# A change to a kernel

A Trainium2 kernel in Tile for eight cores. Each change is traced through the code before it is run; then its result is given, and at the end why.

## The inputs

From the reference program:

~~~python
kernel_name = 'mk_perceiver_d1_seqx_r4_3a2d67'
~~~

The reference program's inputs, by name, type and shape, before any split over the cores:

~~~text
x: bfloat16 [64, 64, 256]
ctx_1024: bfloat16 [64, 256, 256]
L0_xattn_Wq: bfloat16 [256, 256]
L0_xattn_bq: bfloat16 [256]
L0_xattn_Wk: bfloat16 [256, 256]
L0_xattn_bk: bfloat16 [256]
L0_xattn_Wv: bfloat16 [256, 256]
L0_xattn_bv: bfloat16 [256]
L0_xattn_Wo: bfloat16 [256, 256]
L0_xattn_bo: bfloat16 [256]
L0_attn_w_qkv: bfloat16 [256, 768]
L0_attn_b_qkv: bfloat16 [768]
L0_attn_w_out: bfloat16 [256, 256]
L0_attn_b_out: bfloat16 [256]
L0_ffn_w_gate: bfloat16 [1024, 256]
L0_ffn_w_up: bfloat16 [1024, 256]
L0_ffn_w_down: bfloat16 [256, 1024]
~~~

## The kernel

This version passes the check below.

~~~python
from concourse import mybir, bass
import concourse.tile as tile
from concourse.masks import make_identity
BF = mybir.dt.bfloat16
F16 = mybir.dt.float16
F32 = mybir.dt.float32
AF = mybir.ActivationFunctionType
OP = mybir.AluOpType
AX = mybir.AxisListType
PSUM = bass.MemoryType.PSUM
MAGIC = 1536.0
NEG = -1.0e38
EPS = 1e-5
CORES = [list(range(8))]
def input_shard_spec():
    a = ("core_a", "core_b", "hbm")
    return {
        "x": (a, None, None),
        "ctx_1024": (a, None, None),
        "L0_ffn_w_gate": (a, None),
        "L0_ffn_w_up": (a, None),
        "L0_ffn_w_down": (None, a),
    }
def kernel(tc, ins, outs):
    nc = tc.nc
    with (
        tc.tile_pool(name="cst", bufs=1) as cst,
        tc.tile_pool(name="big", bufs=1) as big,
        tc.tile_pool(name="wk", bufs=2) as wk,
        tc.tile_pool(name="psS", bufs=2, space=PSUM) as psS,
        tc.tile_pool(name="psA", bufs=2, space=PSUM) as psA,
        tc.tile_pool(name="psC", bufs=2, space=PSUM) as psC,
    ):
        nc.scalar.preload_act_table_set("exp_and_others")
        x_sb = cst.tile([128, 4, 256], BF, name="x_sb")
        ctx = cst.tile([128, 16, 256], BF, name="ctx")
        wnat = cst.tile([128, 4, 2, 256], BF, name="wnat")
        wqkv = cst.tile([128, 2, 768], BF, name="wqkv")
        wout = cst.tile([128, 2, 256], BF, name="wout")
        brow = cst.tile([12, 128], BF, name="brow")
        bo_b = cst.tile([128, 2, 256], BF, name="bo_b")
        wgu = cst.tile([128, 2, 256], BF, name="wgu")
        wdn = cst.tile([128, 2, 128], BF, name="wdn")
        def rows(ap):
            return ap.rearrange("(c p) f -> p c f", p=128)
        cv = rows(ins["ctx_1024"][:, :, :].rearrange("b t f -> (b t) f"))
        xv = rows(ins["x"][:, :, :].rearrange("b t f -> (b t) f"))
        ld = nc.sync.dma_start
        def ldw(i):
            n = ["Wq", "Wk", "Wv", "Wo"][i]
            ld(out=wnat[:, i], in_=rows(ins["L0_xattn_" + n][:, :]))
        def ldc(g):
            ld(out=ctx[:, 4 * g : 4 * g + 4], in_=cv[:, 4 * g : 4 * g + 4])
        ld(out=x_sb[:], in_=xv)
        ldc(0)
        ldw(1)
        ldw(0)
        ldw(2)
        for i, (n, k) in enumerate([("L0_xattn_bq", 2), ("L0_xattn_bk", 2), ("L0_xattn_bv", 2), ("L0_attn_b_qkv", 6)]):
            ld(out=brow[2 * i : 2 * i + k, :], in_=ins[n][:].rearrange("(c p) -> c p", p=128))
        ldc(1)
        ld(out=wgu[:, 0], in_=ins["L0_ffn_w_gate"][:, :])
        ld(out=wgu[:, 1], in_=ins["L0_ffn_w_up"][:, :])
        ld(out=wdn[:], in_=rows(ins["L0_ffn_w_down"][:, :]))
        ldc(2)
        ldw(3)
        for i, n in enumerate(["L0_xattn_bo", "L0_attn_b_out"]):
            ld(out=bo_b[:, i], in_=ins[n][:].unsqueeze(0).to_broadcast([128, 256]))
        ldc(3)
        ld(out=wqkv[:], in_=rows(ins["L0_attn_w_qkv"][:, :]))
        ld(out=wout[:], in_=rows(ins["L0_attn_w_out"][:, :]))
        ident = cst.tile([128, 128], BF, name="ident")
        make_identity(nc, ident[:])
        ident16 = cst.tile([128, 128], F16, name="ident16")
        nc.vector.tensor_copy(ident16[:], ident[:])
        ones = cst.tile([128, 128], F32, name="ones")
        nc.vector.memset(ones[:], 1.0)
        mask8 = cst.tile([128, 8], F32, name="mask8")
        nc.vector.tensor_reduce(mask8[:], ident[:].rearrange("p (h e) -> p h e", e=16), axis=AX.X, op=OP.add)
        mask4 = cst.tile([128, 4], F32, name="mask4")
        nc.vector.tensor_tensor(mask4[:], mask8[:, 0:4], mask8[:, 4:8], op=OP.add)
        cneg = cst.tile([128, 8, 64], BF, name="cneg")
        nc.gpsimd.memset(cneg[:], 0.0)
        for hf in range(2):
            nc.gpsimd.affine_select(
                out=cneg[64 * hf : 64 * hf + 64],
                in_=cneg[64 * hf : 64 * hf + 64],
                compare_op=OP.is_ge,
                fill=NEG,
                base=0,
                pattern=[[0, 8], [1, 64]],
                channel_multiplier=-1,
            )
        mhalf = cst.tile([128, 4], F32, name="mhalf")
        nc.vector.memset(mhalf[:], -0.5)
        vaug = big.tile([128, 16, 16, 17], BF, name="vaug")
        nc.gpsimd.memset(vaug[:, :, :, 16:17], 1.0)
        vaug2 = big.tile([128, 4, 16, 17], BF, name="vaug2")
        nc.gpsimd.memset(vaug2[:, :, :, 16:17], 1.0)
        def ln_stats(src, n, nm):
            st = wk.tile([128, n, 6], F32, name="st" + nm)
            mv = wk.tile([128, n, 2], F32, name="mv" + nm)
            ve = wk.tile([128, n], F32, name="ve" + nm)
            rs = wk.tile([128, n], F32, name="rs" + nm)
            for i in range(n):
                nc.vector.bn_stats(st[:, i], src[:, i])
            for i in range(n):
                nc.vector.bn_aggr(mv[:, i], st[:, i])
            nc.vector.tensor_scalar(ve[:], mv[:, :, 1], EPS, None, op0=OP.add)
            nc.gpsimd.tensor_tensor(rs[:], ve[:], mhalf[:, 0:n], op=OP.pow)
            return mv, rs
        def ln_T(src, n, dst, nm, pool, eng):
            mv, rs = ln_stats(src, n, nm)
            nb = wk.tile([128, n], F32, name="nb" + nm)
            nc.vector.scalar_tensor_tensor(nb[:], mv[:, :, 0], -1.0, rs[:], op0=OP.mult, op1=OP.mult)
            xn = wk.tile([128, n, 256], BF, name="xn" + nm)
            for i in range(n):
                eng[i % len(eng)].tensor_scalar(
                    xn[:, i], src[:, i], rs[:, i : i + 1], nb[:, i : i + 1], op0=OP.mult, op1=OP.add
                )
            pt = pool.tile([128, 2, n * 128], BF, name="pt" + nm, tag="m")
            for i in range(n):
                for c in range(2):
                    nc.tensor.transpose(pt[:, c, i * 128 : i * 128 + 128], xn[:, i, c * 128 : c * 128 + 128], ident[:])
            nc.vector.tensor_copy(dst, pt[:])
        wT = cst.tile([128, 4, 2, 256], BF, name="wT")
        def weight_T(i, eng):
            pt = psA.tile([128, 2, 256], BF, name="ptw", tag="m")
            for ic in range(2):
                for oc in range(2):
                    nc.tensor.transpose(
                        pt[:, ic, oc * 128 : oc * 128 + 128], wnat[:, i, oc, ic * 128 : ic * 128 + 128], ident[:]
                    )
            if eng is nc.scalar:
                nc.scalar.copy(wT[:, i], pt[:])
            else:
                eng.tensor_copy(wT[:, i], pt[:])
        bias = cst.tile([128, 12], F32, name="bias")
        BQ, BK, BV, BQ2, BK2, BV2 = 0, 2, 4, 6, 8, 10
        xnT = big.tile([128, 2, 512], BF, name="xnT")
        qT = big.tile([128, 2, 512], BF, name="qT")
        qbd = big.tile([128, 4, 2, 4, 128], BF, name="qbd")
        kT = big.tile([128, 2, 2048], BF, name="kT")
        rec_all = big.tile([128, 16, 8], F32, name="rec_all")
        xb = big.tile([128, 4, 256], F32, name="xb")
        x1 = big.tile([128, 4, 256], F32, name="x1")
        x1b = big.tile([128, 4, 256], F32, name="x1b")
        x2 = big.tile([128, 4, 256], F32, name="x2")
        mine = big.tile([128, 4, 256], BF, name="mine")
        def q_blocks(eng, dst, QT):
            for h in range(4):
                eng.tensor_scalar(dst[:, :, h], QT, mask4[:, h : h + 1], 1.0, op0=OP.mult, op1=OP.mult)
        def prologue():
            ln_T(x_sb, 4, xnT[:], "a", psC, [nc.vector, nc.gpsimd])
            weight_T(0, nc.scalar)
            weight_T(1, nc.vector)
            weight_T(2, nc.scalar)
            pb = psC.tile([128, 12], BF, name="pb", tag="m")
            nc.tensor.transpose(pb[:], brow[:], ident[0:12, 0:12])
            nc.vector.tensor_copy(bias[:], pb[:])
        def q_proj():
            for hg in range(2):
                pq = psC.tile([128, 512], F32, name="pq", tag="m")
                for ic in range(2):
                    nc.tensor.matmul(
                        pq[:], wT[:, 0, ic, hg * 128 : hg * 128 + 128], xnT[:, ic], start=ic == 0, stop=ic == 1
                    )
                if hg == 0:
                    nc.vector.tensor_scalar(qT[:, hg], pq[:], bias[:, BQ + hg : BQ + hg + 1], None, op0=OP.add)
                else:
                    nc.scalar.activation(qT[:, hg], pq[:], AF.Identity, bias=bias[:, BQ + hg : BQ + hg + 1])
            for g in range(4):
                q_blocks(nc.vector if g == 0 else nc.gpsimd, qbd[:, g], qT[:, :, g * 128 : g * 128 + 128])
                if g == 1:
                    for g2 in range(4):
                        nc.gpsimd.tensor_tensor(xb[:, g2], x_sb[:, g2], bo_b[:, 0], op=OP.add)
        def normalize(v, slot, nm):
            on = wk.tile([128, 2, 8, 16], BF, name="on" + nm)
            nc.vector.reciprocal(rec_all[:, slot : slot + 2], v[:, :, :, 16])
            nc.vector.tensor_tensor(
                on[:],
                v[:, :, :, 0:16],
                rec_all[:, slot : slot + 2].unsqueeze(3).to_broadcast([128, 2, 8, 16]),
                op=OP.mult,
            )
            return on
        def out_T(on, bcol, nm):
            pt = psC.tile([128, 2, 128], BF, name="po" + nm, tag="m")
            for b in range(2):
                nc.tensor.transpose(pt[:, b], on[:, b].rearrange("p i e -> p (i e)"), ident[:])
            oT = wk.tile([128, 2, 128], BF, name="oT" + nm)
            for hg in range(2):
                o_, i_ = oT[:, hg].rearrange("p (b q) -> p b q", b=2), pt[:, :, hg * 64 : hg * 64 + 64]
                bc = bias[:, bcol + hg : bcol + hg + 1]
                if hg == 0:
                    nc.vector.tensor_scalar(o_, i_, bc, None, op0=OP.add)
                else:
                    nc.scalar.activation(o_, i_, AF.Identity, bias=bc)
            return oT
        eS = {}
        def xa(g):
            cT = wk.tile([128, 2, 512], BF, name="cT")
            pt = psA.tile([128, 2, 512], BF, name="ptc", tag="m")
            for c in range(4):
                for ic in range(2):
                    nc.tensor.transpose(
                        pt[:, ic, c * 128 : c * 128 + 128], ctx[:, 4 * g + c, ic * 128 : ic * 128 + 128], ident[:]
                    )
            nc.vector.tensor_copy(cT[:], pt[:])
            for hg in range(2):
                pk = psA.tile([128, 512], F32, name="pk", tag="m")
                for ic in range(2):
                    nc.tensor.matmul(
                        pk[:], wT[:, 1, ic, hg * 128 : hg * 128 + 128], cT[:, ic], start=ic == 0, stop=ic == 1
                    )
                nc.vector.tensor_scalar(
                    kT[:, hg, g * 512 : g * 512 + 512], pk[:], bias[:, BK + hg : BK + hg + 1], None, op0=OP.add
                )
            for b in range(2):
                pv = psA.tile([128, 2, 256], F32, name="pv", tag="m")
                for kc in range(2):
                    for ic in range(2):
                        nc.tensor.matmul(
                            pv[:, kc],
                            cT[:, ic, (2 * b + kc) * 128 : (2 * b + kc) * 128 + 128],
                            wT[:, 2, ic],
                            start=ic == 0,
                            stop=ic == 1,
                        )
                c0 = 4 * g + 2 * b
                nc.scalar.copy(vaug[:, c0 : c0 + 2, :, 0:16], pv[:].rearrange("p k (h e) -> p k h e", e=16))
        def xs(g):
            for b in range(2):
                bb = 2 * g + b
                for kc in range(2):
                    s = psS.tile([128, 2, 2, 4, 64], F32, name="s", tag="S")
                    for hg in range(2):
                        for j in range(2):
                            nc.tensor.matmul(
                                s[:, j, hg],
                                kT[64 * j : 64 * j + 64, hg, bb * 256 + kc * 128 : bb * 256 + kc * 128 + 128],
                                qbd[64 * j : 64 * j + 64, g, hg, :, b * 64 : b * 64 + 64],
                                start=True,
                                stop=True,
                            )
                    e = wk.tile([128, 2, 2, 4, 64], BF, name="e", tag="e", bufs=8)
                    nc.scalar.activation(e[:], s[:], AF.Exp, scale=0.25)
                    eS[bb, kc] = e
        def xc(g):
            po = psC.tile([128, 2, 8, 17], F32, name="po", tag="m")
            for b in range(2):
                bb = 2 * g + b
                for i in range(8):
                    for hg in range(2):
                        for kc in range(2):
                            nc.tensor.matmul(
                                po[64 * hg : 64 * hg + 64, b, i],
                                eS[bb, kc][:, i // 4, hg, i % 4],
                                vaug[:, 2 * bb + kc, 8 * hg + i],
                                start=kc == 0,
                                stop=kc == 1,
                            )
            on = normalize(po, 2 * g, "x")
            oT = out_T(on, BV, "x")
            pw = psC.tile([128, 256], F32, name="pw", tag="m")
            for hg in range(2):
                nc.tensor.matmul(pw[:], oT[:, hg], wT[:, 3, hg], start=hg == 0, stop=hg == 1)
            nc.vector.tensor_tensor(x1[:, g], pw[:], xb[:, g], op=OP.add)
            nc.gpsimd.tensor_tensor(x1b[:, g], x1[:, g], bo_b[:, 1], op=OP.add)
        st2 = {}
        def sa(hf):
            yT = wk.tile([128, 2, 256], BF, name="yT")
            ln_T(x1[:, 2 * hf : 2 * hf + 2], 2, yT[:], "b", psC, [nc.gpsimd])
            q2 = wk.tile([128, 2, 256], BF, name="q2")
            k2 = wk.tile([128, 2, 256], BF, name="k2")
            qb2 = wk.tile([128, 2, 2, 4, 128], BF, name="qb2")
            for dst, f0, bc in ((k2, 2, BK2), (q2, 0, BQ2)):
                p = psC.tile([128, 2, 256], F32, name="pqk", tag="m")
                for hg in range(2):
                    f = f0 + hg
                    for ic in range(2):
                        nc.tensor.matmul(
                            p[:, hg], wqkv[:, ic, f * 128 : f * 128 + 128], yT[:, ic], start=ic == 0, stop=ic == 1
                        )
                for hg in range(2):
                    b_ = bias[:, bc + hg : bc + hg + 1]
                    if f0 == 0:
                        nc.vector.tensor_scalar(dst[:, hg], p[:, hg], b_, None, op0=OP.add)
                    else:
                        nc.scalar.activation(dst[:, hg], p[:, hg], AF.Identity, bias=b_)
            for g in range(2):
                q_blocks(nc.gpsimd if hf == 0 else nc.vector, qb2[:, g], q2[:, :, g * 128 : g * 128 + 128])
            for g in range(2):
                pv = psC.tile([128, 256], F32, name="pv2", tag="m")
                for ic in range(2):
                    nc.tensor.matmul(
                        pv[:], yT[:, ic, g * 128 : g * 128 + 128], wqkv[:, ic, 512:768], start=ic == 0, stop=ic == 1
                    )
                nc.scalar.copy(vaug2[:, 2 * hf + g, :, 0:16], pv[:].rearrange("p (h e) -> p h e", e=16))
            st2[hf] = (k2, qb2)
        def ss(hf, g):
            k2, qb2 = st2[hf]
            s = psS.tile([128, 2, 2, 4, 64], F32, name="s2", tag="S")
            for j in range(2):
                nc.tensor.matmul(
                    s[:, j].rearrange("p g h q -> p (g h q)"), ident[:], cneg[:].rearrange("p h q -> p (h q)"),
                    start=True, stop=False, skip_group_check=True,
                )
            for hg in range(2):
                for j in range(2):
                    for b in range(2):
                        nc.tensor.matmul(
                            s[64 * b : 64 * b + 64, j, hg],
                            k2[64 * j : 64 * j + 64, hg, g * 128 + b * 64 : g * 128 + b * 64 + 64],
                            qb2[64 * j : 64 * j + 64, g, hg, :, b * 64 : b * 64 + 64],
                            start=False,
                            stop=True,
                            skip_group_check=True,
                        )
            e = wk.tile([128, 2, 2, 4, 64], BF, name="e2", tag="e", bufs=8)
            nc.scalar.activation(e[:], s[:], AF.Exp, scale=0.25)
            st2[hf, g] = e
        def sc(hf, g):
            e = st2[hf, g]
            t = 2 * hf + g
            po = psS.tile([128, 2, 512], F32, name="po2", tag="S")
            pov = po[:, :, 0:136].rearrange("p b (i e) -> p b i e", e=17)
            for i in range(8):
                for b in range(2):
                    for hg in range(2):
                        nc.tensor.matmul(
                            pov[64 * hg : 64 * hg + 64, b, i],
                            e[64 * b : 64 * b + 64, i // 4, hg, i % 4],
                            vaug2[64 * b : 64 * b + 64, t, 8 * hg + i],
                            start=True,
                            stop=True,
                        )
            on = normalize(pov, 8 + 2 * t, "s")
            oT = out_T(on, BV2, "s")
            pw = psC.tile([128, 256], F32, name="pw2", tag="m")
            for hg in range(2):
                nc.tensor.matmul(pw[:], oT[:, hg], wout[:, hg], start=hg == 0, stop=hg == 1)
            nc.vector.tensor_tensor(x2[:, t], pw[:], x1b[:, t], op=OP.add)
        wmean = cst.tile([128, 4], F32, name="wmean")
        wall = big.tile([128, 8, 6, 128], BF, name="wall")
        wv3 = [wgu[:, 0], wgu[:, 1], wdn[:].rearrange("p c f -> p (c f)")]
        wparts = cst.tile([128, 8, 4], F32, name="wparts")
        def wx1():
            wsum = cst.tile([128, 4], F32, name="wsum")
            nc.vector.memset(wsum[:], 0.0)
            for i, v in enumerate(wv3):
                nc.vector.tensor_reduce(wsum[:, i : i + 1], v, axis=AX.X, op=OP.add, apply_absolute_value=True)
            psum_w = psC.tile([128, 4], F32, name="psum_w", tag="m")
            nc.tensor.matmul(psum_w[:], ones[:], wsum[:], start=True, stop=True)
            wpart = cst.tile([128, 4], F32, name="wpart")
            nc.vector.tensor_copy(wpart[:], psum_w[:])
            with tc.collective(replica_groups=CORES, shared_outs=[wparts[:]], sems=1) as cc:
                (r0,) = cc.sems
                inc = cc.remote_dma_broadcast_einops(wparts[:], wpart[:], remote_sem=r0, repeat="R p c -> S p R c")
                cc.wait_inc(r0, inc, acquire=[wparts[:]])
        def wx2():
            winv = cst.tile([128, 4], F32, name="winv")
            nc.vector.tensor_reduce(wmean[:], wparts[:].rearrange("p r c -> p c r"), axis=AX.X, op=OP.add)
            nc.vector.tensor_scalar(wmean[:], wmean[:], 1.0 / 262144.0, EPS, op0=OP.mult, op1=OP.max)
            nc.vector.reciprocal(winv[:], wmean[:])
            tern = cst.tile([128, 6, 128], BF, name="tern")
            tpos = cst.tile([128, 6, 128], BF, name="tpos")
            tneg = cst.tile([128, 6, 128], BF, name="tneg")
            for i, v in enumerate(wv3):
                for t, thr, op in ((tpos, 0.5, OP.is_gt), (tneg, -0.5, OP.is_lt)):
                    nc.vector.tensor_scalar(
                        t[:, 2 * i : 2 * i + 2].rearrange("p c f -> p (c f)"),
                        v,
                        winv[:, i : i + 1],
                        thr,
                        op0=OP.mult,
                        op1=op,
                    )
            nc.gpsimd.tensor_tensor(tern[:], tpos[:], tneg[:], op=OP.subtract)
            pt6 = psC.tile([128, 6, 128], BF, name="pt6", tag="m")
            for k in range(6):
                nc.tensor.transpose(pt6[:, k], tern[:, k], ident[:])
            wmine = cst.tile([128, 6, 128], BF, name="wmine")
            nc.vector.tensor_copy(wmine[:], pt6[:])
            with tc.collective(replica_groups=CORES, shared_outs=[wall[:]], sems=1) as cc:
                (r0,) = cc.sems
                inc = cc.remote_dma_broadcast_einops(wall[:], wmine[:], remote_sem=r0, repeat="R p k c -> S p R k c")
                cc.wait_inc(r0, inc, acquire=[wall[:]])
        fst = {}
        def fa(g):
            mx = wk.tile([128, 10], F32, name="mx", bufs=4)
            mv, rs = ln_stats(x2[:, g : g + 1], 1, "c")
            yc = wk.tile([128, 256], F32, name="yc")
            nc.vector.tensor_scalar(yc[:], x2[:, g], mv[:, 0, 0:1], None, op0=OP.subtract)
            nc.vector.tensor_reduce(mx[:, 0:1], yc[:], axis=AX.X, op=OP.max, apply_absolute_value=True)
            nc.vector.tensor_scalar(mx[:, 0:1], mx[:, 0:1], rs[:, 0:1], EPS, op0=OP.mult, op1=OP.max)
            nc.vector.reciprocal(mx[:, 1:2], mx[:, 0:1])
            nc.vector.tensor_scalar(mx[:, 1:2], mx[:, 1:2], rs[:, 0:1], 127.0, op0=OP.mult, op1=OP.mult)
            yi = wk.tile([128, 256], F16, name="yi")
            nc.vector.tensor_scalar(yi[:], yc[:], mx[:, 1:2], MAGIC, op0=OP.mult, op1=OP.add)
            nc.vector.tensor_scalar(mx[:, 2:4], wmean[:, 0:2], mx[:, 0:1], 1.0 / 127.0, op0=OP.mult, op1=OP.mult)
            pt = psC.tile([128, 2, 128], F16, name="pty", tag="m")
            for c in range(2):
                nc.tensor.transpose(pt[:, c], yi[:, c * 128 : c * 128 + 128], ident16[:])
            yT = wk.tile([128, 2, 128], BF, name="yT3")
            nc.vector.tensor_scalar(yT[:], pt[:], MAGIC, 127.0, op0=OP.subtract, op1=OP.min)
            fst[g] = (mx, yT)
        def fb(g):
            mx, yT = fst[g]
            h = wk.tile([128, 1024], F32, name="h")
            for hf in range(2):
                p = psS.tile([128, 2, 512], F32, name="pgu", tag="S")
                for m in range(2):
                    for ic in range(2):
                        nc.tensor.matmul(
                            p[:, m],
                            yT[:, ic],
                            wall[:, 4 * hf : 4 * hf + 4, 2 * m + ic],
                            start=ic == 0,
                            stop=ic == 1,
                        )
                sg = wk.tile([128, 512], F32, name="sg")
                nc.scalar.activation(sg[:], p[:, 0], AF.Silu, scale=mx[:, 2:3])
                nc.vector.scalar_tensor_tensor(
                    h[:, hf * 512 : hf * 512 + 512], p[:, 1], mx[:, 3:4], sg[:], op0=OP.mult, op1=OP.mult
                )
                nc.vector.tensor_reduce(
                    mx[:, 7 + hf : 8 + hf], h[:, hf * 512 : hf * 512 + 512], axis=AX.X, op=OP.max, apply_absolute_value=True
                )
            nc.vector.tensor_scalar(mx[:, 4:5], mx[:, 7:8], mx[:, 8:9], EPS, op0=OP.max, op1=OP.max)
            nc.vector.reciprocal(mx[:, 5:6], mx[:, 4:5])
            nc.vector.tensor_scalar(mx[:, 5:6], mx[:, 5:6], 127.0, None, op0=OP.mult)
            hi = wk.tile([128, 1024], F16, name="hi")
            nc.gpsimd.tensor_scalar(hi[:], h[:], mx[:, 5:6], MAGIC, op0=OP.mult, op1=OP.add)
            fst[g] = (mx, hi)
        def fc(g):
            mx, hi = fst[g]
            pth = psA.tile([128, 8, 128], F16, name="pth", tag="m")
            for c in range(8):
                nc.tensor.transpose(pth[:, c], hi[:, c * 128 : c * 128 + 128], ident16[:])
            hT = wk.tile([128, 8, 128], BF, name="hT")
            nc.vector.tensor_scalar(hT[:], pth[:], MAGIC, 127.0, op0=OP.subtract, op1=OP.min)
            py = psA.tile([128, 256], F32, name="py", tag="m")
            for c in range(8):
                nc.tensor.matmul(py[:], hT[:, c], wall[:, c, 4:6].rearrange("p k c -> p (k c)"), start=c == 0, stop=c == 7)
            nc.vector.tensor_scalar(mx[:, 6:7], wmean[:, 2:3], mx[:, 4:5], 1.0 / 127.0, op0=OP.mult, op1=OP.mult)
            nc.vector.scalar_tensor_tensor(mine[:, g], py[:], mx[:, 6:7], x2[:, g], op0=OP.mult, op1=OP.add)
        ov = outs[0][:, :, :].rearrange("b t f -> (b t) f").rearrange("(r c p) f -> c p r f", p=128, c=4)
        def send(g):
            ev = big.tile([128, 8, 256], BF, name=f"every{g}")
            with tc.collective(replica_groups=CORES, shared_outs=[ev[:]], sems=1) as cc:
                (r0,) = cc.sems
                inc = cc.remote_dma_broadcast_einops(ev[:], mine[:, g], remote_sem=r0, repeat="R p f -> S p R f")
                cc.wait_inc(r0, inc, acquire=[ev[:]])
            nc.sync.dma_start(out=ov[g], in_=ev[:])
        prologue()
        xa(0)
        q_proj()
        xs(0)
        xa(1)
        wx1()
        weight_T(3, nc.vector)
        xs(1)
        xc(0)
        xa(2)
        wx2()
        xs(2)
        xc(1)
        sa(0)
        xa(3)
        xs(3)
        ss(0, 0)
        ss(0, 1)
        xc(2)
        sc(0, 0)
        xc(3)
        sa(1)
        sc(0, 1)
        ss(1, 0)
        ss(1, 1)
        fa(0)
        sc(1, 0)
        fa(1)
        sc(1, 1)
        fb(0)
        fa(2)
        fb(1)
        fc(0)
        fa(3)
        send(0)
        fb(2)
        fc(1)
        send(1)
        fb(3)
        fc(2)
        send(2)
        fc(3)
        send(3)
~~~

## The check

Each version is built for the chip and then run in the instruction-level simulator with its race detector on. The run must end, and the outputs must be finite and agree with the reference within bounds. A version can fail by a data race, a semaphore race, a deadlock, NaN or inf, wrong values, a read of memory that it has not written, or a refusal by the build. The simulator fills memory that was never written with NaN and refuses most reads of bytes that still belong to an earlier tile. Tile gives a tile its slot at its first write; tiles of one tag take their slots in the order in which the code first writes them, while other ready work may be reordered; a deadlock over slots is found when the kernel is built.

## Change 1, to the kernel above

~~~diff
--- before.py
+++ after.py
@@ -56,12 +56,12 @@
         ldw(1)
         ldw(0)
         ldw(2)
+        ld(out=wgu[:, 0], in_=ins["L0_ffn_w_gate"][:, :])
+        ld(out=wgu[:, 1], in_=ins["L0_ffn_w_up"][:, :])
+        ld(out=wdn[:], in_=rows(ins["L0_ffn_w_down"][:, :]))
         for i, (n, k) in enumerate([("L0_xattn_bq", 2), ("L0_xattn_bk", 2), ("L0_xattn_bv", 2), ("L0_attn_b_qkv", 6)]):
             ld(out=brow[2 * i : 2 * i + k, :], in_=ins[n][:].rearrange("(c p) -> c p", p=128))
         ldc(1)
-        ld(out=wgu[:, 0], in_=ins["L0_ffn_w_gate"][:, :])
-        ld(out=wgu[:, 1], in_=ins["L0_ffn_w_up"][:, :])
-        ld(out=wdn[:], in_=rows(ins["L0_ffn_w_down"][:, :]))
         ldc(2)
         ldw(3)
         for i, n in enumerate(["L0_xattn_bo", "L0_attn_b_out"]):
@@ -77,8 +77,8 @@
         nc.vector.memset(ones[:], 1.0)
         mask8 = cst.tile([128, 8], F32, name="mask8")
         nc.vector.tensor_reduce(mask8[:], ident[:].rearrange("p (h e) -> p h e", e=16), axis=AX.X, op=OP.add)
-        mask4 = cst.tile([128, 4], F32, name="mask4")
-        nc.vector.tensor_tensor(mask4[:], mask8[:, 0:4], mask8[:, 4:8], op=OP.add)
+        mask2 = cst.tile([128, 2], F32, name="mask2")
+        nc.vector.tensor_reduce(mask2[:], mask8[:].rearrange("p (j h) -> p h j", h=2), axis=AX.X, op=OP.add)
         cneg = cst.tile([128, 8, 64], BF, name="cneg")
         nc.gpsimd.memset(cneg[:], 0.0)
         for hf in range(2):
@@ -94,9 +94,9 @@
         mhalf = cst.tile([128, 4], F32, name="mhalf")
         nc.vector.memset(mhalf[:], -0.5)
         vaug = big.tile([128, 16, 16, 17], BF, name="vaug")
-        nc.gpsimd.memset(vaug[:, :, :, 16:17], 1.0)
+        nc.vector.memset(vaug[:, :, :, 16:17], 1.0)
         vaug2 = big.tile([128, 4, 16, 17], BF, name="vaug2")
-        nc.gpsimd.memset(vaug2[:, :, :, 16:17], 1.0)
+        nc.vector.memset(vaug2[:, :, :, 16:17], 1.0)
         def ln_stats(src, n, nm):
             st = wk.tile([128, n, 6], F32, name="st" + nm)
             mv = wk.tile([128, n, 2], F32, name="mv" + nm)
@@ -109,14 +109,12 @@
             nc.vector.tensor_scalar(ve[:], mv[:, :, 1], EPS, None, op0=OP.add)
             nc.gpsimd.tensor_tensor(rs[:], ve[:], mhalf[:, 0:n], op=OP.pow)
             return mv, rs
-        def ln_T(src, n, dst, nm, pool, eng):
+        def ln_T(src, n, dst, nm, pool):
             mv, rs = ln_stats(src, n, nm)
-            nb = wk.tile([128, n], F32, name="nb" + nm)
-            nc.vector.scalar_tensor_tensor(nb[:], mv[:, :, 0], -1.0, rs[:], op0=OP.mult, op1=OP.mult)
             xn = wk.tile([128, n, 256], BF, name="xn" + nm)
             for i in range(n):
-                eng[i % len(eng)].tensor_scalar(
-                    xn[:, i], src[:, i], rs[:, i : i + 1], nb[:, i : i + 1], op0=OP.mult, op1=OP.add
+                nc.vector.tensor_scalar(
+                    xn[:, i], src[:, i], mv[:, i, 0:1], rs[:, i : i + 1], op0=OP.subtract, op1=OP.mult
                 )
             pt = pool.tile([128, 2, n * 128], BF, name="pt" + nm, tag="m")
             for i in range(n):
@@ -138,8 +136,7 @@
         bias = cst.tile([128, 12], F32, name="bias")
         BQ, BK, BV, BQ2, BK2, BV2 = 0, 2, 4, 6, 8, 10
         xnT = big.tile([128, 2, 512], BF, name="xnT")
-        qT = big.tile([128, 2, 512], BF, name="qT")
-        qbd = big.tile([128, 4, 2, 4, 128], BF, name="qbd")
+        qbd = big.tile([128, 2, 2, 512], BF, name="qbd")
         kT = big.tile([128, 2, 2048], BF, name="kT")
         rec_all = big.tile([128, 16, 8], F32, name="rec_all")
         xb = big.tile([128, 4, 256], F32, name="xb")
@@ -147,33 +144,53 @@
         x1b = big.tile([128, 4, 256], F32, name="x1b")
         x2 = big.tile([128, 4, 256], F32, name="x2")
         mine = big.tile([128, 4, 256], BF, name="mine")
-        def q_blocks(eng, dst, QT):
-            for h in range(4):
-                eng.tensor_scalar(dst[:, :, h], QT, mask4[:, h : h + 1], 1.0, op0=OP.mult, op1=OP.mult)
+        orow = cst.tile([128, 2, 256], F32, name="orow")
+        bmask = cst.tile([128, 4, 2], F32, name="bmask")
+        def q_blocks(dst, P, col, eng):
+            for h in range(2):
+                if eng is nc.vector:
+                    eng.tensor_scalar(
+                        dst[:, h], P, bias[:, col : col + 1], mask2[:, h : h + 1], op0=OP.add, op1=OP.mult
+                    )
+                else:
+                    c = col if col < 2 else col - 4
+                    eng.activation(
+                        dst[:, h], P, AF.Identity, bias=bmask[:, c, h : h + 1], scale=mask2[:, h : h + 1]
+                    )
         def prologue():
-            ln_T(x_sb, 4, xnT[:], "a", psC, [nc.vector, nc.gpsimd])
+            ln_T(x_sb, 4, xnT[:], "a", psC)
             weight_T(0, nc.scalar)
             weight_T(1, nc.vector)
             weight_T(2, nc.scalar)
             pb = psC.tile([128, 12], BF, name="pb", tag="m")
             nc.tensor.transpose(pb[:], brow[:], ident[0:12, 0:12])
             nc.vector.tensor_copy(bias[:], pb[:])
-        def q_proj():
-            for hg in range(2):
-                pq = psC.tile([128, 512], F32, name="pq", tag="m")
+            for i, c in enumerate((0, 6)):
+                nc.vector.tensor_tensor(
+                    bmask[:, 2 * i : 2 * i + 2],
+                    bias[:, c : c + 2].unsqueeze(2).to_broadcast([128, 2, 2]),
+                    mask2[:].unsqueeze(1).to_broadcast([128, 2, 2]),
+                    op=OP.mult,
+                )
+        def out_bias(i, W, bcol):
+            bv_b = cst.tile([128, 2, 128], BF, name=f"bv_b{i}")
+            for hg in range(2):
+                nc.vector.tensor_scalar(bv_b[:, hg], ones[:], bias[:, bcol + hg : bcol + hg + 1], None, op0=OP.mult)
+            pr = psC.tile([128, 256], F32, name="pr", tag="m")
+            for hg in range(2):
+                nc.tensor.matmul(pr[:], bv_b[:, hg], W[:, hg], start=hg == 0, stop=hg == 1)
+            nc.vector.tensor_tensor(orow[:, i], pr[:], bo_b[:, i], op=OP.add)
+        def q_proj(t0, n):
+            for hg in range(2):
+                pq = psC.tile([128, n], F32, name="pq", tag="m")
                 for ic in range(2):
                     nc.tensor.matmul(
-                        pq[:], wT[:, 0, ic, hg * 128 : hg * 128 + 128], xnT[:, ic], start=ic == 0, stop=ic == 1
-                    )
-                if hg == 0:
-                    nc.vector.tensor_scalar(qT[:, hg], pq[:], bias[:, BQ + hg : BQ + hg + 1], None, op0=OP.add)
-                else:
-                    nc.scalar.activation(qT[:, hg], pq[:], AF.Identity, bias=bias[:, BQ + hg : BQ + hg + 1])
+                        pq[:], wT[:, 0, ic, hg * 128 : hg * 128 + 128], xnT[:, ic, t0 : t0 + n], start=ic == 0, stop=ic == 1
+                    )
+                q_blocks(qbd[:, hg, :, t0 : t0 + n], pq[:], BQ + hg, nc.vector if hg == 0 else nc.scalar)
+        def add_rows():
             for g in range(4):
-                q_blocks(nc.vector if g == 0 else nc.gpsimd, qbd[:, g], qT[:, :, g * 128 : g * 128 + 128])
-                if g == 1:
-                    for g2 in range(4):
-                        nc.gpsimd.tensor_tensor(xb[:, g2], x_sb[:, g2], bo_b[:, 0], op=OP.add)
+                nc.gpsimd.tensor_tensor(xb[:, g], x_sb[:, g], orow[:, 0], op=OP.add)
         def normalize(v, slot, nm):
             on = wk.tile([128, 2, 8, 16], BF, name="on" + nm)
             nc.vector.reciprocal(rec_all[:, slot : slot + 2], v[:, :, :, 16])
@@ -184,18 +201,14 @@
                 op=OP.mult,
             )
             return on
-        def out_T(on, bcol, nm):
+        def out_T(on, nm):
             pt = psC.tile([128, 2, 128], BF, name="po" + nm, tag="m")
             for b in range(2):
                 nc.tensor.transpose(pt[:, b], on[:, b].rearrange("p i e -> p (i e)"), ident[:])
             oT = wk.tile([128, 2, 128], BF, name="oT" + nm)
-            for hg in range(2):
-                o_, i_ = oT[:, hg].rearrange("p (b q) -> p b q", b=2), pt[:, :, hg * 64 : hg * 64 + 64]
-                bc = bias[:, bcol + hg : bcol + hg + 1]
-                if hg == 0:
-                    nc.vector.tensor_scalar(o_, i_, bc, None, op0=OP.add)
-                else:
-                    nc.scalar.activation(o_, i_, AF.Identity, bias=bc)
+            nc.vector.tensor_copy(
+                oT[:].rearrange("p h (b q) -> p h b q", b=2), pt[:].rearrange("p b (h q) -> p h b q", h=2)
+            )
             return oT
         eS = {}
         def xa(g):
@@ -233,17 +246,18 @@
             for b in range(2):
                 bb = 2 * g + b
                 for kc in range(2):
-                    s = psS.tile([128, 2, 2, 4, 64], F32, name="s", tag="S")
+                    s = psS.tile([128, 2, 2, 2, 2, 64], F32, name="s", tag="S")
                     for hg in range(2):
-                        for j in range(2):
+                        for j in range(4):
                             nc.tensor.matmul(
-                                s[:, j, hg],
-                                kT[64 * j : 64 * j + 64, hg, bb * 256 + kc * 128 : bb * 256 + kc * 128 + 128],
-                                qbd[64 * j : 64 * j + 64, g, hg, :, b * 64 : b * 64 + 64],
+                                s[:, j % 2, j // 2, hg],
+                                kT[32 * j : 32 * j + 32, hg, bb * 256 + kc * 128 : bb * 256 + kc * 128 + 128],
+                                qbd[32 * j : 32 * j + 32, hg, :, bb * 64 : bb * 64 + 64],
                                 start=True,
                                 stop=True,
+                                tile_position=(32 * j, 0),
                             )
-                    e = wk.tile([128, 2, 2, 4, 64], BF, name="e", tag="e", bufs=8)
+                    e = wk.tile([128, 2, 2, 2, 2, 64], BF, name="e", tag="e", bufs=8)
                     nc.scalar.activation(e[:], s[:], AF.Exp, scale=0.25)
                     eS[bb, kc] = e
         def xc(g):
@@ -255,41 +269,39 @@
                         for kc in range(2):
                             nc.tensor.matmul(
                                 po[64 * hg : 64 * hg + 64, b, i],
-                                eS[bb, kc][:, i // 4, hg, i % 4],
+                                eS[bb, kc][:, (i // 2) % 2, i // 4, hg, i % 2],
                                 vaug[:, 2 * bb + kc, 8 * hg + i],
                                 start=kc == 0,
                                 stop=kc == 1,
                             )
             on = normalize(po, 2 * g, "x")
-            oT = out_T(on, BV, "x")
+            oT = out_T(on, "x")
             pw = psC.tile([128, 256], F32, name="pw", tag="m")
             for hg in range(2):
                 nc.tensor.matmul(pw[:], oT[:, hg], wT[:, 3, hg], start=hg == 0, stop=hg == 1)
             nc.vector.tensor_tensor(x1[:, g], pw[:], xb[:, g], op=OP.add)
-            nc.gpsimd.tensor_tensor(x1b[:, g], x1[:, g], bo_b[:, 1], op=OP.add)
+            nc.gpsimd.tensor_tensor(x1b[:, g], x1[:, g], orow[:, 1], op=OP.add)
         st2 = {}
         def sa(hf):
             yT = wk.tile([128, 2, 256], BF, name="yT")
-            ln_T(x1[:, 2 * hf : 2 * hf + 2], 2, yT[:], "b", psC, [nc.gpsimd])
-            q2 = wk.tile([128, 2, 256], BF, name="q2")
+            ln_T(x1[:, 2 * hf : 2 * hf + 2], 2, yT[:], "b", psC)
             k2 = wk.tile([128, 2, 256], BF, name="k2")
-            qb2 = wk.tile([128, 2, 2, 4, 128], BF, name="qb2")
-            for dst, f0, bc in ((k2, 2, BK2), (q2, 0, BQ2)):
-                p = psC.tile([128, 2, 256], F32, name="pqk", tag="m")
-                for hg in range(2):
-                    f = f0 + hg
-                    for ic in range(2):
-                        nc.tensor.matmul(
-                            p[:, hg], wqkv[:, ic, f * 128 : f * 128 + 128], yT[:, ic], start=ic == 0, stop=ic == 1
-                        )
-                for hg in range(2):
-                    b_ = bias[:, bc + hg : bc + hg + 1]
-                    if f0 == 0:
-                        nc.vector.tensor_scalar(dst[:, hg], p[:, hg], b_, None, op0=OP.add)
-                    else:
-                        nc.scalar.activation(dst[:, hg], p[:, hg], AF.Identity, bias=b_)
-            for g in range(2):
-                q_blocks(nc.gpsimd if hf == 0 else nc.vector, qb2[:, g], q2[:, :, g * 128 : g * 128 + 128])
+            qb2 = wk.tile([128, 2, 2, 256], BF, name="qb2")
+            def proj(dst, f):
+                for ic in range(2):
+                    nc.tensor.matmul(dst, wqkv[:, ic, f * 128 : f * 128 + 128], yT[:, ic], start=ic == 0, stop=ic == 1)
+            for hg, eng in ((0, nc.vector), (1, nc.scalar)):
+                p = psC.tile([128, 256], F32, name="pq2", tag="m")
+                proj(p[:], hg)
+                q_blocks(qb2[:, hg], p[:], BQ2 + hg, eng)
+            for hg, eng in ((0, nc.vector), (1, nc.scalar)):
+                p = psC.tile([128, 256], F32, name="pk2", tag="m")
+                proj(p[:], 2 + hg)
+                b_ = bias[:, BK2 + hg : BK2 + hg + 1]
+                if eng is nc.vector:
+                    nc.vector.tensor_scalar(k2[:, hg], p[:], b_, None, op0=OP.add)
+                else:
+                    nc.scalar.activation(k2[:, hg], p[:], AF.Identity, bias=b_)
             for g in range(2):
                 pv = psC.tile([128, 256], F32, name="pv2", tag="m")
                 for ic in range(2):
@@ -300,24 +312,26 @@
             st2[hf] = (k2, qb2)
         def ss(hf, g):
             k2, qb2 = st2[hf]
-            s = psS.tile([128, 2, 2, 4, 64], F32, name="s2", tag="S")
+            s = psS.tile([128, 2, 2, 2, 2, 64], F32, name="s2", tag="S")
             for j in range(2):
                 nc.tensor.matmul(
-                    s[:, j].rearrange("p g h q -> p (g h q)"), ident[:], cneg[:].rearrange("p h q -> p (h q)"),
+                    s[:, j].rearrange("p j g h q -> p (j g h q)"), ident[:], cneg[:].rearrange("p h q -> p (h q)"),
                     start=True, stop=False, skip_group_check=True,
                 )
             for hg in range(2):
-                for j in range(2):
-                    for b in range(2):
+                for b in range(2):
+                    t0 = g * 128 + b * 64
+                    for j in range(4):
                         nc.tensor.matmul(
-                            s[64 * b : 64 * b + 64, j, hg],
-                            k2[64 * j : 64 * j + 64, hg, g * 128 + b * 64 : g * 128 + b * 64 + 64],
-                            qb2[64 * j : 64 * j + 64, g, hg, :, b * 64 : b * 64 + 64],
+                            s[64 * b : 64 * b + 64, j % 2, j // 2, hg],
+                            k2[32 * j : 32 * j + 32, hg, t0 : t0 + 64],
+                            qb2[32 * j : 32 * j + 32, hg, :, t0 : t0 + 64],
                             start=False,
                             stop=True,
                             skip_group_check=True,
+                            tile_position=(32 * j, 64 * b),
                         )
-            e = wk.tile([128, 2, 2, 4, 64], BF, name="e2", tag="e", bufs=8)
+            e = wk.tile([128, 2, 2, 2, 2, 64], BF, name="e2", tag="e", bufs=8)
             nc.scalar.activation(e[:], s[:], AF.Exp, scale=0.25)
             st2[hf, g] = e
         def sc(hf, g):
@@ -330,13 +344,13 @@
                     for hg in range(2):
                         nc.tensor.matmul(
                             pov[64 * hg : 64 * hg + 64, b, i],
-                            e[64 * b : 64 * b + 64, i // 4, hg, i % 4],
+                            e[64 * b : 64 * b + 64, (i // 2) % 2, i // 4, hg, i % 2],
                             vaug2[64 * b : 64 * b + 64, t, 8 * hg + i],
                             start=True,
                             stop=True,
                         )
             on = normalize(pov, 8 + 2 * t, "s")
-            oT = out_T(on, BV2, "s")
+            oT = out_T(on, "s")
             pw = psC.tile([128, 256], F32, name="pw2", tag="m")
             for hg in range(2):
                 nc.tensor.matmul(pw[:], oT[:, hg], wout[:, hg], start=hg == 0, stop=hg == 1)
@@ -349,7 +363,8 @@
             wsum = cst.tile([128, 4], F32, name="wsum")
             nc.vector.memset(wsum[:], 0.0)
             for i, v in enumerate(wv3):
-                nc.vector.tensor_reduce(wsum[:, i : i + 1], v, axis=AX.X, op=OP.add, apply_absolute_value=True)
+                junk = wk.tile([128, 256], BF, name="junk")
+                nc.scalar.activation(junk[:], v, AF.Abs, accum_out=wsum[:, i : i + 1])
             psum_w = psC.tile([128, 4], F32, name="psum_w", tag="m")
             nc.tensor.matmul(psum_w[:], ones[:], wsum[:], start=True, stop=True)
             wpart = cst.tile([128, 4], F32, name="wpart")
@@ -376,7 +391,7 @@
                         op0=OP.mult,
                         op1=op,
                     )
-            nc.gpsimd.tensor_tensor(tern[:], tpos[:], tneg[:], op=OP.subtract)
+            nc.vector.tensor_tensor(tern[:], tpos[:], tneg[:], op=OP.subtract)
             pt6 = psC.tile([128, 6, 128], BF, name="pt6", tag="m")
             for k in range(6):
                 nc.tensor.transpose(pt6[:, k], tern[:, k], ident[:])
@@ -407,7 +422,7 @@
             fst[g] = (mx, yT)
         def fb(g):
             mx, yT = fst[g]
-            h = wk.tile([128, 1024], F32, name="h")
+            h = wk.tile([128, 1024], BF, name="h")
             for hf in range(2):
                 p = psS.tile([128, 2, 512], F32, name="pgu", tag="S")
                 for m in range(2):
@@ -419,19 +434,23 @@
                             start=ic == 0,
                             stop=ic == 1,
                         )
-                sg = wk.tile([128, 512], F32, name="sg")
+                sg = wk.tile([128, 512], BF, name="sg")
+                up = wk.tile([128, 512], BF, name="up")
                 nc.scalar.activation(sg[:], p[:, 0], AF.Silu, scale=mx[:, 2:3])
-                nc.vector.scalar_tensor_tensor(
-                    h[:, hf * 512 : hf * 512 + 512], p[:, 1], mx[:, 3:4], sg[:], op0=OP.mult, op1=OP.mult
-                )
-                nc.vector.tensor_reduce(
-                    mx[:, 7 + hf : 8 + hf], h[:, hf * 512 : hf * 512 + 512], axis=AX.X, op=OP.max, apply_absolute_value=True
-                )
-            nc.vector.tensor_scalar(mx[:, 4:5], mx[:, 7:8], mx[:, 8:9], EPS, op0=OP.max, op1=OP.max)
+                nc.scalar.copy(up[:], p[:, 1])
+                nc.vector.tensor_tensor(h[:, hf * 512 : hf * 512 + 512], up[:], sg[:], op=OP.mult)
+            ab = wk.tile([128, 512], BF, name="ab")
+            nc.vector.tensor_tensor(ab[:], h[:, 0:512], h[:, 512:1024], op=OP.abs_max)
+            n = 256
+            while n >= 64:
+                nc.vector.tensor_tensor(ab[:, 0:n], ab[:, 0:n], ab[:, n : 2 * n], op=OP.max)
+                n //= 2
+            nc.vector.tensor_reduce(mx[:, 7:8], ab[:, 0:64], axis=AX.X, op=OP.max)
+            nc.vector.tensor_scalar(mx[:, 4:5], mx[:, 7:8], mx[:, 3:4], EPS, op0=OP.mult, op1=OP.max)
             nc.vector.reciprocal(mx[:, 5:6], mx[:, 4:5])
-            nc.vector.tensor_scalar(mx[:, 5:6], mx[:, 5:6], 127.0, None, op0=OP.mult)
+            nc.vector.tensor_scalar(mx[:, 5:6], mx[:, 5:6], mx[:, 3:4], 127.0, op0=OP.mult, op1=OP.mult)
             hi = wk.tile([128, 1024], F16, name="hi")
-            nc.gpsimd.tensor_scalar(hi[:], h[:], mx[:, 5:6], MAGIC, op0=OP.mult, op1=OP.add)
+            nc.vector.tensor_scalar(hi[:], h[:], mx[:, 5:6], MAGIC, op0=OP.mult, op1=OP.add)
             fst[g] = (mx, hi)
         def fc(g):
             mx, hi = fst[g]
@@ -454,16 +473,20 @@
                 cc.wait_inc(r0, inc, acquire=[ev[:]])
             nc.sync.dma_start(out=ov[g], in_=ev[:])
         prologue()
+        q_proj(0, 256)
         xa(0)
-        q_proj()
+        wx1()
         xs(0)
+        q_proj(256, 256)
+        weight_T(3, nc.vector)
+        out_bias(0, wT[:, 3], BV)
+        out_bias(1, wout, BV2)
+        add_rows()
         xa(1)
-        wx1()
-        weight_T(3, nc.vector)
+        wx2()
         xs(1)
         xc(0)
         xa(2)
-        wx2()
         xs(2)
         xc(1)
         sa(0)
~~~

### Trace

1. Hunks in order.
- Loads: `wgu`/`wdn` move ahead of `brow`.
- Masks: `mask4` becomes `mask2` [128,2].
- `vaug`/`vaug2` ones columns: memset moves from GpSimd to Vector.
- `ln_T`: `nb` is gone; subtract mean, then multiply by `rs`.
- `qbd` becomes [128,2,2,512] and `qT` goes; `orow` and `bmask` are new.
- `q_blocks` reads PSUM directly; `out_bias`, `add_rows` and a split `q_proj(t0, n)` are new.
- `out_T` has no bias and is a single copy.
- `xs`/`ss`: four K=32 row tiles replace two K=64 tiles; `s` becomes [128,2,2,2,2,64].
- `xc`/`sc`: index of `e`. `sa`: one PSUM tile per projection half.
- `wx1`: Abs with `accum_out`. `wx2`: subtract on Vector. `fb`: bf16 `h`, `sg`, `up`, `ab`. The call order changes.

2. Masks. `mask8[p,h]` is 1 when p//16 = h. Under "p (j h) -> p h j" with h=2, `mask2[p,h]` is 1 when (p//16)%2 = h. A 32-partition row tile j holds heads 2j and 2j+1, so masking by parity leaves exactly one head per column block. The mask matches the tiling.

3. `q_blocks`. Vector computes (P + bias)·mask with two fp32 pointers, which share a dtype as needed. Scalar computes mask·P + `bmask`. Is the `bmask` index right? `(0, 6)` fills columns 0:2 from bias 0:2 and 2:4 from bias 6:8. `c = col if col < 2 else col - 4` maps 6 and 7 to 2 and 3, and `prologue` writes these before `q_proj`. That closes it.

4. Bias folding. Attention weights sum to one, so a value bias adds bv@Wo to each row. `out_bias` builds `bv_b[:, hg]` with the feature on partitions and the same value in all 128 columns; the product is the same row on each partition, plus `bo_b[:, i]`. `out_bias(0, wT[:, 3], BV)` follows `weight_T(3, ...)`, and both precede `add_rows()`. `orow[:, 1]` is written before `xc(0)` reads it. Two f-string names keep the two `bv_b` tiles apart in the one-buffer pool.

5. `out_T`. The destination view is oT[p,h,b,q] and the source view pt[p,b,(h q)] is reordered to p h b q. Both are [128,2,2,64], and the move is the one the two former instructions made. The shapes agree.

6. Head order in `s`. Written at `s[:, j % 2, j // 2, hg]`, slice [128,2,64], head pair h. The reader in `xc` takes `[(i // 2) % 2, i // 4, hg, i % 2]`. For i=0 this is [0,0,hg,0]; for i=5, j=2, it is [0,1,hg,1]; for i=7, j=3, it is [1,1,hg,1]. All agree with the writers. Values would be right if the PSUM writes land.

7. Banks of `s`. The free size is 2·2·2·2·64 = 1024 fp32 = 4096 bytes, two 2 KiB banks. The outermost index selects the bank, and it is `j % 2`. With hg=0:
- j=0: rows 0–31, bank 0, columns 0–127.
- j=1: rows 32–63, bank 1, columns 0–127.
- j=2: rows 64–95, bank 0, columns 256–383.
- j=3: rows 96–127, bank 1, columns 256–383.
With hg=1 the same banks come again at columns 128–255 and 384–511. The output covers all 128 partitions, so all four quadrants are shared.

8. Does anything order j=0 against j=2? Both are TensorE matmuls issued with `tile_position=(32 * j, 0)`, in different row groups. The Trainium skill's TensorE page gives such matmuls as concurrent, with starts about 4 ns apart, while N=128 takes about 53 ns even warm. The one matmul between them (j=1) is in another row group and does not hold j=2 back. Thus j=0 and j=2 can write bank 0 in the same cycles, and j=1 and j=3 bank 1.

9. Is same-bank writing harmless at disjoint columns? The PSUM page of the Trainium skill says that different row tiles may not access one bank at the same time, that software must synchronise them, and that two such writes in one bank × quadrant were measured to raise the collision error at four or more fp32 columns. Here there are 128 columns. Queue order starts and completes them in order, but it does not keep their streams apart. Tile supplies queue order only between two TensorE instructions, and the exception is exactly row tiles. No wait is written in the loop.

10. Contrast with the version before: `s[:, j, hg]` with j in 0..1 gave row tile 0 bank 0 and row tile 64 bank 1. `po2` in `sc` likewise places row tile b in its own bank through [128, 2, 512]. The new layout breaks that separation: two banks now serve four row tiles.

11. `ss` has the same pattern: j=0 and j=2 at `s[64 * b : 64 * b + 64, j % 2, ...]` share bank and quadrants, at `tile_position=(32 * j, 64 * b)`. The `cneg` matmuls use all 128 rows and clear the bits once per bank; the later `start=False` writes add, so accumulation itself is sound.

12. `wx1`. `junk` is per-trip, and Abs with accumulator output into `wsum` columns zeroed by memset gives the sum whether the accumulator overwrites or adds. Column 3 stays 0 from the memset. The loads of `wgu`/`wdn` precede. The change to Vector in `wx2` has both inputs at partition 0.

13. `fb`. `mx[:, 3:4]` is positive, so max|up·sg|·mx3 equals the former maximum. `abs_max` halves 1024 to 512; the loop runs n=256, 128, 64 and leaves 64 columns, which are then reduced. `mx[:, 5:6]` = 127·mx3/mx4 scales the unscaled h. bf16 rounding may move some quantised steps by one, a small error. Column 8 is no longer read.

14. Slots. Tag "S" still takes one 4 KiB tile at a time from two buffers, tag "e" still meets `xc(0)` before `xs(2)`, and `psC` tiles are each read soon after their writes. `q_proj(256, 256)` after `xs(0)` only supplies columns 256–511, first needed at bb=4, that is `xs(2)`. `qbd` shrinks from 8 to 4 KiB. No cycle and no unwritten read show up.

15. Weighing. Arithmetic, indices and slots hold. The fault met first is in the first `xs(0)`: matmuls of row tiles 0 and 64 write PSUM bank 0, all quadrants, with nothing between them but queue order, and 32 and 96 do so in bank 1. It recurs in every `xs` and `ss`. The forecast is a PSUM bank conflict reported as a race. The remaining doubt is whether the checker models concurrent row tiles.

Verdict before the run: it fails with a data race (chance of passing: 27 in 100).

### Result

The version failed with a data race.

~~~text
concourse.bass_interp.WorkerRaceCondition: Worker process crashed during simulation: 1 (exit code 1), 2 (exit code 1), 3 (exit code 1), 5 (exit code 1), 6 (exit code 1), 7 (exit code 1), 8 (exit code 1)
Worker 1 raised bass_rust.PsumBankConflict: PSUM bank conflict (core 0): PE WRITE(s_295) and the earlier PE WRITE(s_295) both use PSUM bank 0, partitions 0-31, and nothing orders them: the earlier instruction is PE instruction #93 and engine PE is only synchronized with PE instructions through #75. PSUM collision: two Tensor Engine matmuls from different row tiles (stationary operands at SBUF partitions 0 and 64, tiling mode 32x128) write the same PSUM bank quadrant (partitions 0-127 and 0-127) without ordering. The PE array runs different row tiles of one tiling mode concurrently; on trn2 thi [cut]
Prior Instruction I-296 :  PE Matmult out=[dt.float32@s_295_set:[[1024, 128], [1, 128]]] in=[dt.bfloat16@qbd_172_set:[[2048, 32], [512, 2], [1, 64]], dt.bfloat16@kT_173_set:[[4096, 32], [1, 128]]] start_tensor_calc=True stop_tensor_calc=True tile_size=(32, 128) tile_position=(0, 0) ldweights=False  layer=timed_kernel
Current Instruction I-298 :  PE Matmult out=[dt.float32@s_295_set+256:[[1024, 128], [1, 128]]] in=[dt.bfloat16@qbd_172_set+131072:[[2048, 32], [512, 2], [1, 64]], dt.bfloat16@kT_173_set+262144:[[4096, 32], [1, 128]]] start_tensor_calc=True stop_tensor_calc=True tile_size=(32, 128) tile_position=(64, 0) ldweights=False  layer=timed_kernel
Prior Instruction Traceback:
File "kernel.py", line 479, in kernel
xs(0)
File "kernel.py", line 252, in xs
nc.tensor.matmul(
~~~

## Trying a fix

Steps 7 to 9 found it: I-296 and I-298 are j=0 and j=2 of `xs(0)`, `tile_position` (0, 0) and (64, 0), both in PSUM bank 0 at partitions 0-127. The outer index `j % 2` is the slip; step 11's `ss` repeats it. Each bank needs one row tile.

~~~diff
--- before.py
+++ after.py
@@ -246,10 +246,10 @@
             for b in range(2):
                 bb = 2 * g + b
-                for kc in range(2):
+                for jp in range(2):
                     s = psS.tile([128, 2, 2, 2, 2, 64], F32, name="s", tag="S")
                     for hg in range(2):
-                        for j in range(4):
+                        for kc, j in [(kc, 2 * jp + jj) for kc in range(2) for jj in range(2)]:
                             nc.tensor.matmul(
-                                s[:, j % 2, j // 2, hg],
+                                s[:, j % 2, kc, hg],
                                 kT[32 * j : 32 * j + 32, hg, bb * 256 + kc * 128 : bb * 256 + kc * 128 + 128],
                                 qbd[32 * j : 32 * j + 32, hg, :, bb * 64 : bb * 64 + 64],
@@ -260,5 +260,5 @@
                     e = wk.tile([128, 2, 2, 2, 2, 64], BF, name="e", tag="e", bufs=8)
                     nc.scalar.activation(e[:], s[:], AF.Exp, scale=0.25)
-                    eS[bb, kc] = e
+                    eS[bb, jp] = e
         def xc(g):
             po = psC.tile([128, 2, 8, 17], F32, name="po", tag="m")
@@ -270,5 +270,5 @@
                             nc.tensor.matmul(
                                 po[64 * hg : 64 * hg + 64, b, i],
-                                eS[bb, kc][:, (i // 2) % 2, i // 4, hg, i % 2],
+                                eS[bb, i // 4][:, (i // 2) % 2, kc, hg, i % 2],
                                 vaug[:, 2 * bb + kc, 8 * hg + i],
                                 start=kc == 0,
@@ -311,5 +311,5 @@
                 nc.scalar.copy(vaug2[:, 2 * hf + g, :, 0:16], pv[:].rearrange("p (h e) -> p h e", e=16))
             st2[hf] = (k2, qb2)
-        def ss(hf, g):
+        def ss(hf, jp):
             k2, qb2 = st2[hf]
             s = psS.tile([128, 2, 2, 2, 2, 64], F32, name="s2", tag="S")
@@ -320,9 +320,9 @@
                 )
             for hg in range(2):
-                for b in range(2):
+                for g, b in [(g, b) for g in range(2) for b in range(2)]:
                     t0 = g * 128 + b * 64
-                    for j in range(4):
+                    for j in (2 * jp, 2 * jp + 1):
                         nc.tensor.matmul(
-                            s[64 * b : 64 * b + 64, j % 2, j // 2, hg],
+                            s[64 * b : 64 * b + 64, j % 2, g, hg],
                             k2[32 * j : 32 * j + 32, hg, t0 : t0 + 64],
                             qb2[32 * j : 32 * j + 32, hg, :, t0 : t0 + 64],
@@ -334,7 +334,6 @@
             e = wk.tile([128, 2, 2, 2, 2, 64], BF, name="e2", tag="e", bufs=8)
             nc.scalar.activation(e[:], s[:], AF.Exp, scale=0.25)
-            st2[hf, g] = e
+            st2[hf, jp] = e
         def sc(hf, g):
-            e = st2[hf, g]
             t = 2 * hf + g
             po = psS.tile([128, 2, 512], F32, name="po2", tag="S")
@@ -345,5 +344,5 @@
                         nc.tensor.matmul(
                             pov[64 * hg : 64 * hg + 64, b, i],
-                            e[64 * b : 64 * b + 64, (i // 2) % 2, i // 4, hg, i % 2],
+                            st2[hf, i // 4][64 * b : 64 * b + 64, (i // 2) % 2, g, hg, i % 2],
                             vaug2[64 * b : 64 * b + 64, t, 8 * hg + i],
                             start=True,
~~~

Each `s` tile now takes row tiles 2·jp and 2·jp+1, one per bank; the exponential stands between it and the slot's next tile. `kc` or `g` fills the freed dimension, so shapes and tile counts stay. Both `ss` calls of a half precede its first `sc`, and `xc` follows both `jp` tiles. The `e` tiles of `ss` live slightly longer, within eight buffers. A hidden fault in the untested tail, such as bf16 values in `fb`, is the main doubt. Chance of passing: 80 in 100.

The patched version stopped with an error in the simulator.

~~~text
concourse.bass_interp.WorkerFailure: Worker process crashed during simulation: 1 (exit code 1), 2 (exit code 1), 3 (exit code 1), 4 (exit code 1), 5 (exit code 1), 6 (exit code 1), 7 (exit code 1), 8 (exit code 1)
Worker 1 raised NotImplementedError: DVE TensorTensor wait:S[DVE_88]>=150 out=[dt.bfloat16@ab_1364_set:[[512, 128], [1, 512]]] in=[dt.bfloat16@h_1343_set:[[1024, 128], [1, 512]], dt.bfloat16@h_1343_set+512:[[1024, 128], [1, 512]]] op=AluOpType.abs_max  update:S[DVE_88]++1 layer=timed_kernel: abs_max has no VectorE implementation on trn2 (neuron-cc rejects it); use GpSimd
(The other workers' errors are in this exception's `raised`, and on stderr.)
~~~

### A second try, on top of the first

The bank conflict no longer shows; the run reached `fb`, where a fault it had hidden appears. The message names a DVE TensorTensor with `op=AluOpType.abs_max`, output `ab_1364_set` of 512 bf16 columns, inputs the two 512-column halves of `h_1343_set`, and says that VectorE has no `abs_max` on trn2. That is the first folding line after `ab` is allocated, which the change added in place of `tensor_reduce` with `apply_absolute_value=True`. It is the only printed `abs_max`; the loop below it uses plain `max`. A repair that keeps the fold with plain `max` must supply absolute values before it. The message suggests GpSimd. ScalarE's `AF.Abs`, already used on bf16 in `wx1`, supplies them too, and then VectorE keeps the whole bf16 fold with `max`. The signed `h` must stay for `hi`, so the magnitudes need a tile of their own.

~~~diff
--- before.py
+++ after.py
@@ -440,5 +440,7 @@
                 nc.vector.tensor_tensor(h[:, hf * 512 : hf * 512 + 512], up[:], sg[:], op=OP.mult)
             ab = wk.tile([128, 512], BF, name="ab")
-            nc.vector.tensor_tensor(ab[:], h[:, 0:512], h[:, 512:1024], op=OP.abs_max)
+            ha = wk.tile([128, 1024], BF, name="ha")
+            nc.scalar.activation(ha[:], h[:], AF.Abs)
+            nc.vector.tensor_tensor(ab[:], ha[:, 0:512], ha[:, 512:1024], op=OP.max)
             n = 256
             while n >= 64:
~~~

`ha` holds the magnitude of every element of `h`, exact in bf16, so a plain `max` of its halves gives what the refused operation meant, and all later folds see non-negative values. The tile costs 2 KiB per partition in each of two buffers, 4 KiB in all, which `h` gave up when it became bf16. It waits on `h` alone and forms no cycle. What remains is whether bf16 `sg`, `up` and `h` stay inside the bounds. Chance of passing: 84 in 100.

The patched version passed the check.

The two runs confirm both repairs: no bank conflict was reported after the first, and the version with `AF.Abs` stayed within the bounds, though it was not run on a chip. The patch cures both faults. It does add dependencies: in `fb` the `AF.Abs` pass waits for `h` and the fold waits for that pass, and each `sc` now needs the exponentials of both `ss` calls of its half. The `ha` tile does not wait on `h` alone, as the second try says: it has two buffers, so from the third `fb` on its write also waits for the fold that last read its buffer. One row tile per bank, which the first try calls a need, is this patch's choice: the rule also allows row tiles to share a bank in different quadrants, or when a wait orders them. It keeps the 32-row tiles and the bf16 fold, and gives up the two-input absolute fold, for a ScalarE pass over 1024 columns and the tile `ha`. The code shows no further place to mend.

## Why change 1 failed

The deciding rule is in the Trainium skill's PSUM page: different row tiles must not write one bank × quadrant at the same time, and software has to order them. Starting in queue order does not prevent the overlap. Before the change, `s[:, j, hg]` gave each of the two row tiles its own bank.

The second run showed a second rule, from its message: VectorE has no `abs_max` on trn2 and the compiler rejects it. Before the change the magnitudes came from `tensor_reduce` with `apply_absolute_value=True`.

A chip would be harmed by the first fault: the same page measured this collision as error 1004 at four or more fp32 columns per matmul, and here there are 128. This kernel on a chip: not run.

The trace in hindsight. Steps 7 to 9 decided the first fault, and they hold: the column ranges (0–127 and 256–383) and the 128 columns per matmul agree with the code. Step 10 correctly names what protected the earlier kernel.

Step 13 missed the second fault. It followed the arithmetic of `abs_max` down to 64 columns but did not ask whether VectorE has the operation, so step 15's "Arithmetic, indices and slots hold" left open whether each engine can run what it is given. The first fault stopped the run before `fb` could show this.

The first result settles the doubt in step 15 whether the checker models concurrent row tiles: it does. The same conflict in `ss` (step 11), and the pair of row tiles 32 and 96 in bank 1, were not reported, since the run stopped in `xs(0)`. The patched version removes both. Its pass also bears out step 13's view that the bf16 rounding stays small enough for the check.

To carry over. When a matmul is split into more row tiles, compute the PSUM bank of every row tile's output from the strides: two row tiles of one tiling mode must not share a bank × quadrant with only queue order between them, even at disjoint columns. When a change brings in a new operation, check also that its engine has it.
